# Layer-0 attention: input loads and output-weight preparation spread over the step loop, with extra warm-up matmuls

A Trainium2 kernel in raw Bass, reviewed for correctness before it was run.

## The reference

~~~python
import numpy as np
import jax
import jax.numpy as jnp
def _softmax(x, axis=-1):
    return jax.nn.softmax(x, axis=axis)
def _gelu(x):
    return jax.nn.gelu(x, approximate=True)
def _silu(x):
    return jax.nn.silu(x)
def _sigmoid(x):
    return jax.nn.sigmoid(x)
def _layernorm(x, axis=-1, eps=1e-05):
    m = jnp.mean(x, axis=axis, keepdims=True)
    v = jnp.var(x, axis=axis, keepdims=True)
    return (x - m) / jnp.sqrt(v + eps)
def _scatter_add(tgt, idx, src, axis=0):
    return tgt.at[idx].add(src)
def _segment_sum(src, seg, n):
    return jax.ops.segment_sum(src, seg, n)
kernel_name = 'mk_prb_d2_jaxref_r4_36f51a'
def setup_inputs(seed: int=0):
    np.random.seed(seed)
    _w = jnp.asarray
    def _L0_attn_setup():
        import jax, jax.numpy as jnp
        import numpy as np
        DIM = 512
        N_HEADS = 32
        N_KV_HEADS = 8
        ROPE_THETA = 10000.0
        def _rope(x, theta):
            B, N, H, D = x.shape
            freq = theta ** (-(jnp.arange(D // 2, dtype=jnp.float32) * (2.0 / D)))
            phase = jnp.arange(N, dtype=jnp.float32)[:, None] * freq[None, :]
            c = jnp.cos(phase)[None, :, None, :]
            s = jnp.sin(phase)[None, :, None, :]
            x0, x1 = (x[..., 0::2], x[..., 1::2])
            return jnp.stack([x0 * c - x1 * s, x0 * s + x1 * c], axis=-1).reshape(B, N, H, D)
        key = jax.random.key(seed)
        k0, k1, k2, k3, k4 = jax.random.split(key, 5)
        B, N = (2, 256)
        kv_dim = DIM // (N_HEADS // N_KV_HEADS)
        return {'x': jax.random.normal(k0, (B, N, DIM), jnp.float32), 'wq': jax.random.normal(k1, (DIM, DIM), jnp.float32) * 0.02, 'wk': jax.random.normal(k2, (DIM, kv_dim), jnp.float32) * 0.02, 'wv': jax.random.normal(k3, (DIM, kv_dim), jnp.float32) * 0.02, 'wo': jax.random.normal(k4, (DIM, DIM), jnp.float32) * 0.02}
    _L0_attn_in = _L0_attn_setup()
    def _L0_ffn_setup():
        import jax, jax.numpy as jnp
        import numpy as np
        D_MODEL = 512
        D_EXPERT = 2048
        EPS = 1e-08
        def ternary_quant(w):
            scale = jnp.mean(jnp.abs(w)) + EPS
            q = jnp.clip(jnp.round(w / scale), -1.0, 1.0) * scale
            return w + jax.lax.stop_gradient(q - w)
        key = jax.random.key(seed)
        k_x, k_up, k_gate, k_down = jax.random.split(key, 4)
        std_in = 1.0 / np.sqrt(D_MODEL)
        std_exp = 1.0 / np.sqrt(D_EXPERT)
        return {'x': jax.random.normal(k_x, (4, 512, D_MODEL), dtype=jnp.float32), 'W_up': jax.random.normal(k_up, (D_EXPERT, D_MODEL), dtype=jnp.float32) * std_in, 'W_gate': jax.random.normal(k_gate, (D_EXPERT, D_MODEL), dtype=jnp.float32) * std_in, 'W_down': jax.random.normal(k_down, (D_MODEL, D_EXPERT), dtype=jnp.float32) * std_exp}
    _L0_ffn_in = _L0_ffn_setup()
    def _L1_attn_setup():
        import jax, jax.numpy as jnp
        import numpy as np
        DIM = 512
        key = jax.random.key(seed)
        ks = jax.random.split(key, 9)
        scale = 1.0 / np.sqrt(DIM)
        x = jax.random.normal(ks[0], (4, 1024, DIM), dtype=jnp.float32)
        def lin(kw, kb):
            W = jax.random.uniform(kw, (DIM, DIM), jnp.float32, -scale, scale)
            b = jax.random.uniform(kb, (DIM,), jnp.float32, -scale, scale)
            return (W, b)
        Wq, bq = lin(ks[1], ks[2])
        Wk, bk = lin(ks[3], ks[4])
        Wv, bv = lin(ks[5], ks[6])
        Wg, bg = lin(ks[7], ks[8])
        return {'x': x, 'Wq': Wq, 'bq': bq, 'Wk': Wk, 'bk': bk, 'Wv': Wv, 'bv': bv, 'Wg': Wg, 'bg': bg}
    _L1_attn_in = _L1_attn_setup()
    def _L1_ffn_setup():
        import jax, jax.numpy as jnp
        import numpy as np
        N_HEAD = 16
        N_EMBD = 512
        R = 8
        HEAD_DIM = N_EMBD // N_HEAD
        D_STD = HEAD_DIM - R
        THRESHOLD = 0.1
        B, T = (4, 256)
        key = jax.random.key(seed)
        k1, k2, k3, k4, k5 = jax.random.split(key, 5)
        fused_dim = 2 * N_HEAD * D_STD + N_EMBD + 2 * N_HEAD * R
        x = jax.random.normal(k1, (B, T, N_EMBD), dtype=jnp.float32)
        Wa = jax.random.normal(k2, (N_EMBD, fused_dim), dtype=jnp.float32) * 0.02
        Wp = jax.random.normal(k3, (N_EMBD, N_EMBD), dtype=jnp.float32) * 0.02
        w_std = jax.random.uniform(k4, (N_HEAD,), dtype=jnp.float32, minval=0.3, maxval=0.7)
        w_rec = jax.random.uniform(k5, (N_HEAD,), dtype=jnp.float32)
        return {'x': x, 'Wa': Wa, 'Wp': Wp, 'w_std': w_std, 'w_rec': w_rec}
    _L1_ffn_in = _L1_ffn_setup()
    _d = {'L0_attn_x': _L0_attn_in['x'], 'L0_attn_wq': _L0_attn_in['wq'], 'L0_attn_wk': _L0_attn_in['wk'], 'L0_attn_wv': _L0_attn_in['wv'], 'L0_attn_wo': _L0_attn_in['wo'], 'L0_ffn_W_up': _L0_ffn_in['W_up'], 'L0_ffn_W_gate': _L0_ffn_in['W_gate'], 'L0_ffn_W_down': _L0_ffn_in['W_down'], 'L1_attn_Wq': _L1_attn_in['Wq'], 'L1_attn_bq': _L1_attn_in['bq'], 'L1_attn_Wk': _L1_attn_in['Wk'], 'L1_attn_bk': _L1_attn_in['bk'], 'L1_attn_Wv': _L1_attn_in['Wv'], 'L1_attn_bv': _L1_attn_in['bv'], 'L1_attn_Wg': _L1_attn_in['Wg'], 'L1_attn_bg': _L1_attn_in['bg'], 'L1_ffn_Wa': _L1_ffn_in['Wa'], 'L1_ffn_Wp': _L1_ffn_in['Wp'], 'L1_ffn_w_std': _L1_ffn_in['w_std'], 'L1_ffn_w_rec': _L1_ffn_in['w_rec']}
    _x0 = _d['L0_attn_x']
    _d['L0_attn_x'] = jax.random.normal(jax.random.fold_in(jax.random.key(seed), 1), (1, 2048, 512), dtype=_x0.dtype)
    del _x0
    return _d
def reference(L0_attn_x, L0_attn_wq, L0_attn_wk, L0_attn_wv, L0_attn_wo, L0_ffn_W_up, L0_ffn_W_gate, L0_ffn_W_down, L1_attn_Wq, L1_attn_bq, L1_attn_Wk, L1_attn_bk, L1_attn_Wv, L1_attn_bv, L1_attn_Wg, L1_attn_bg, L1_ffn_Wa, L1_ffn_Wp, L1_ffn_w_std, L1_ffn_w_rec):
    def _L0_attn_ref(x, wq, wk, wv, wo):
        import jax, jax.numpy as jnp
        import numpy as np
        DIM = 512
        N_HEADS = 32
        N_KV_HEADS = 8
        ROPE_THETA = 10000.0
        def _rope(x, theta):
            B, N, H, D = x.shape
            freq = theta ** (-(jnp.arange(D // 2, dtype=jnp.float32) * (2.0 / D)))
            phase = jnp.arange(N, dtype=jnp.float32)[:, None] * freq[None, :]
            c = jnp.cos(phase)[None, :, None, :]
            s = jnp.sin(phase)[None, :, None, :]
            x0, x1 = (x[..., 0::2], x[..., 1::2])
            return jnp.stack([x0 * c - x1 * s, x0 * s + x1 * c], axis=-1).reshape(B, N, H, D)
        B, N, D = x.shape
        H, J = (N_HEADS, N_KV_HEADS)
        hd = D // H
        q = (x @ wq).reshape(B, N, H, hd)
        k = (x @ wk).reshape(B, N, J, hd)
        v = (x @ wv).reshape(B, N, J, hd)
        q = _rope(q, ROPE_THETA)
        k = _rope(k, ROPE_THETA)
        rep = H // J
        k = jnp.repeat(k, rep, axis=2)
        v = jnp.repeat(v, rep, axis=2)
        q = q.transpose(0, 2, 1, 3)
        k = k.transpose(0, 2, 1, 3)
        v = v.transpose(0, 2, 1, 3)
        scores = jnp.einsum('bhqd,bhkd->bhqk', q, k) / jnp.sqrt(jnp.float32(hd))
        causal = jnp.tril(jnp.ones((N, N), dtype=bool))
        scores = jnp.where(causal[None, None], scores, -jnp.inf)
        weight = jax.nn.softmax(scores, axis=-1)
        out = jnp.einsum('bhqk,bhkd->bhqd', weight, v)
        out = out.transpose(0, 2, 1, 3).reshape(B, N, D)
        return out @ wo
    def _L0_ffn_ref(x, W_up, W_gate, W_down):
        import jax, jax.numpy as jnp
        import numpy as np
        D_MODEL = 512
        D_EXPERT = 2048
        EPS = 1e-08
        def ternary_quant(w):
            scale = jnp.mean(jnp.abs(w)) + EPS
            q = jnp.clip(jnp.round(w / scale), -1.0, 1.0) * scale
            return w + jax.lax.stop_gradient(q - w)
        wu = ternary_quant(W_up)
        wg = ternary_quant(W_gate)
        wd = ternary_quant(W_down)
        up = jnp.einsum('bsd,ed->bse', x, wu)
        gate = jnp.einsum('bsd,ed->bse', x, wg)
        hidden = jax.nn.silu(up) * gate
        return jnp.einsum('bse,de->bsd', hidden, wd)
    def _L1_attn_ref(x, Wq, bq, Wk, bk, Wv, bv, Wg, bg):
        import jax, jax.numpy as jnp
        import numpy as np
        DIM = 512
        q = jnp.einsum('bsd,ed->bse', x, Wq) + bq
        k = jnp.einsum('bsd,ed->bse', x, Wk) + bk
        v = jnp.einsum('bsd,ed->bse', x, Wv) + bv
        g = jax.nn.sigmoid(jnp.einsum('bsd,ed->bse', x, Wg) + bg)
        kv_state = jnp.cumsum(k * v, axis=1)
        return q * kv_state * g
    def _L1_ffn_ref(x, Wa, Wp, w_std, w_rec):
        import jax, jax.numpy as jnp
        import numpy as np
        N_HEAD = 16
        N_EMBD = 512
        R = 8
        HEAD_DIM = N_EMBD // N_HEAD
        D_STD = HEAD_DIM - R
        THRESHOLD = 0.1
        B, T = (4, 256)
        Bx, Tx, C = x.shape
        H, D, Ds, r = (N_HEAD, HEAD_DIM, D_STD, R)
        s_std = jnp.sqrt(jnp.clip(w_std, 1e-08, None))
        s_rec = jnp.sqrt(jnp.clip(w_rec, 1e-08, None))
        col_scale = jnp.concatenate([jnp.repeat(s_std, Ds), jnp.repeat(s_std, Ds), jnp.ones((C,), dtype=x.dtype), jnp.repeat(s_rec, r), jnp.repeat(s_rec, r)])
        Wb = Wa * col_scale[None, :]
        fused = x @ Wb
        q_std_end = H * Ds
        k_std_end = q_std_end + H * Ds
        v_end = k_std_end + C
        q_low_end = v_end + H * r
        def heads(t, d):
            return t.reshape(Bx, Tx, H, d).transpose(0, 2, 1, 3)
        Q_std = heads(fused[..., :q_std_end], Ds)
        K_std = heads(fused[..., q_std_end:k_std_end], Ds)
        V = heads(fused[..., k_std_end:v_end], D)
        Q_low = heads(fused[..., v_end:q_low_end], r)
        K_low = heads(fused[..., q_low_end:], r)
        use_ra = (w_rec > THRESHOLD)[None, :, None, None]
        q_tail = jnp.where(use_ra, K_low, Q_low)
        k_tail = jnp.where(use_ra, Q_low, K_low)
        Qf = jnp.concatenate([Q_std, q_tail], axis=-1)
        Kf = jnp.concatenate([K_std, k_tail], axis=-1)
        scale = 1.0 / jnp.sqrt(jnp.asarray(D, dtype=x.dtype))
        scores = jnp.einsum('bhtd,bhsd->bhts', Qf, Kf) * scale
        causal = jnp.tril(jnp.ones((Tx, Tx), dtype=bool))
        scores = jnp.where(causal[None, None], scores, jnp.finfo(scores.dtype).min)
        attn = jax.nn.softmax(scores, axis=-1)
        out = jnp.einsum('bhts,bhsd->bhtd', attn, V)
        y = out.transpose(0, 2, 1, 3).reshape(Bx, Tx, C)
        return y @ Wp
    x = L0_attn_x
    xn = _layernorm(x, axis=-1)
    x = x + _L0_attn_ref(xn, L0_attn_wq, L0_attn_wk, L0_attn_wv, L0_attn_wo) + _L0_ffn_ref(xn, L0_ffn_W_up, L0_ffn_W_gate, L0_ffn_W_down)
    xn = _layernorm(x, axis=-1)
    x = x + _L1_attn_ref(xn, L1_attn_Wq, L1_attn_bq, L1_attn_Wk, L1_attn_bk, L1_attn_Wv, L1_attn_bv, L1_attn_Wg, L1_attn_bg) + _L1_ffn_ref(xn, L1_ffn_Wa, L1_ffn_Wp, L1_ffn_w_std, L1_ffn_w_rec)
    return x
_drawn_inputs = setup_inputs
def setup_inputs(seed=0):
    import zlib
    import numpy as np
    out = dict(_drawn_inputs(seed))
    spreads = {}
    factors = {'L0_attn_wq': 8.0,
     'L0_attn_wk': 8.0,
     'L0_attn_wv': 3.101,
     'L0_attn_wo': 3.234,
     'L1_attn_bg': 5.586,
     'L1_ffn_Wa': 8.0,
     'L1_ffn_Wp': 8.0,
     'L1_ffn_w_std': 8.0,
     'L1_ffn_w_rec': 8.0}
    for name, (base, spread) in spreads.items():
        noise = np.random.default_rng([zlib.crc32(name.encode()), seed]).standard_normal(out[name].shape)
        drawn = base * np.exp(spread * noise) if base else spread * noise
        out[name] = jnp.asarray(drawn.astype(out[name].dtype))
    for name, factor in factors.items():
        out[name] = (out[name] * factor).astype(out[name].dtype)
    return out
~~~

## The kernel before

This version passed the check below.

Parts that the change does not touch are left out, as marked.

~~~python
from contextlib import ExitStack
import numpy as np
import concourse.bass as bass
from concourse import mybir
F32 = mybir.dt.float32
F32R = mybir.dt.float32r
ALU = mybir.AluOpType
ACT = mybir.ActivationFunctionType
AX = mybir.AxisListType
P = 128
TOK = 2048
DIM = 512
KT = DIM // P
EXPERT = 2048
QT = TOK // P
CH = 512
NCH = TOK // CH
TPC = CH // P
NEG = -3.0e38
MASKED = -2.0 ** 127
LN_EPS = 1e-5
QUANT_EPS = 1e-8
THRESHOLD = 0.1
# ... lines 24 to 28 left out
def layernorm_steps(c, X, xh, xl, xc, sq, std, rstd, mean, var, ones_mean, eps, S):
# ... lines 30 to 66 left out
    def act_high(act):
        act.wait_ge(S["scaled"], c + 1)
        act.activation(xh[:, :, chunk(c)], xc[:, :, :], ACT.Copy).then_inc(S["high"], 1)
    def dve_low(dve):
        dve.wait_ge(S["high"], c + 1)
        dve.tensor_tensor(xl[:, :, chunk(c)], xc[:, :, :], xh[:, :, chunk(c)].bitcast(F32),
                          ALU.subtract).then_inc(S["low"], 1)
    return dict(mean=pe_mean, centre=dve_centre, square=act_square, var=pe_var, root=act_root,
                scale=dve_scale, high=act_high, low=dve_low)
def product(pe, out, wh, wl, xh, xl):
    for k in range(KT):
        pe.matmul(out, wh(k), xh(k), start=k == 0, stop=False)
# ... lines 79 to 81 left out
LN_SEMS = ("mean", "centred", "squared", "var", "root", "inverse", "scaled", "high", "low")
def project0(nc, keep, done_with, A, X, xh, xl, ones_mean, eps, D):
    with ExitStack() as ctx:
        def sb(n, shape, dt=F32):
            return ctx.enter_context(nc.sbuf_tensor(f"p0_{n}", shape, dt))
        def psum(n, shape):
            return ctx.enter_context(nc.psum_tensor(f"p0_{n}", shape, F32))
        def sem(n):
            done_with.append(keep.enter_context(nc.semaphore(f"p0_{n}")))
            return done_with[-1]
        COLS = QK0 + P
        PIECE = 1024
        NO = 3
# ... lines 95 to 110 left out
        S = {n: sem(n) for n in LN_SEMS}
# ... lines 112 to 143 left out
        def _(sp):
            def load_rope(c):
                sp.dma_start(rope[c % 2][:, :, :], D["rope"][:, :, chunk(c)]).then_inc(rope_in[c % 2], 16)
            for c in range(NCH):
                sp.dma_start(X[:, :, chunk(c)], D["x"].rearrange("(k p) n -> p k n", p=P)[:, :, chunk(c)])\
                    .then_inc(S["x_in"][c], 16)
                for k in ([2 * c, 2 * c + 1] if c < 2 else []):
                    if k >= 2:
                        sp.wait_ge(w_low, k - 1)
                    sp.dma_start(w_raw[k % 2][:, :], D["w0"][k * P:(k + 1) * P, :]).then_inc(w_in[k], 16)
                if c == 0:
                    sp.dma_start(sign[:, :], D["sign"]).then_inc(sign_in, 16)
# ... lines 156 to 189 left out
        def _(pe):
            L = [layernorm_steps(c, X, xh, xl, xc, sq, std, rstd, mean, var, ones_mean, eps, S) for c in range(NCH)]
# ... lines 192 to 201 left out
            L[0]["var"](pe)
            pe.wait_ge(w_low, KT)
            for c in range(NCH):
                if c + 1 < NCH:
# ... lines 206 to 220 left out
        def _(act):
            L = [layernorm_steps(c, X, xh, xl, xc, sq, std, rstd, mean, var, ones_mean, eps, S) for c in range(NCH)]
            def load_piece(n):
                act.dma_start(piece[n % 2][:, :], w_piece(n)).then_inc(piece_in[n % 2], 16)
            def abs_piece(n):
                act.wait_ge(piece_in[n % 2], 16 * (n // 2 + 1))
                act.activation(piece[n % 2][:, :], piece[n % 2][:, :], ACT.Abs,
                               accum_out=parts[:, n // 8, n % 8:n % 8 + 1]).then_inc(summed, 1)
                if n + 2 < n_pieces:
                    act.wait_ge(summed, n + 1)
                    load_piece(n + 2)
            def high(n):
                act.wait_ge(rotated, n + 1)
                if n >= NO:
                    act.wait_ge(out_done[n % NO], out_after[n - NO])
                act.activation(oh[n % NO][:, :], rot[n % 2][:, :], ACT.Copy).then_inc(high_done, 1)
            load_piece(0)
            load_piece(1)
            L[0]["square"](act)
            for k in range(KT):
                act.wait_ge(w_in[k], 16)
                act.activation(wh[:, k, :], w_raw[k % 2][:, :], ACT.Copy).then_inc(w_high, 1)
                if k == 0:
                    L[0]["root"](act)
# ... lines 245 to 268 left out
        def _(dve):
            L = [layernorm_steps(c, X, xh, xl, xc, sq, std, rstd, mean, var, ones_mean, eps, S) for c in range(NCH)]
# ... lines 271 to 296 left out
            for k in range(KT):
                dve.wait_ge(w_high, k + 1)
                dve.tensor_tensor(wl[:, k, :], w_raw[k % 2][:, :], wh[:, k, :].bitcast(F32), ALU.subtract)\
                    .then_inc(w_low, 1)
                if k == 0:
                    L[0]["scale"](dve)
# ... lines 303 to 325 left out
STEPS = len(PASS2_STEPS)
# ... lines 327 to 333 left out
def attention(nc, shared, name, cfg, D, n_layer, neg_ident, mask, X, w_d):
    HG, VH, DH, VW, SCALE = (cfg[k] for k in ("HG", "VH", "DH", "VW", "SCALE"))
    GROUPS, HALVES = cfg["GROUPS"], cfg["HALVES"]
    q_d, k_d, v_d, o_d, z_d, m_d = (D[f"{x}{n_layer}"] for x in "qkvozm")
    PAIRS = HG // 2
    KC = 3 * DH
    KM = KC + 2
    ROWS = P // HALVES
    ONES0 = KC // 32 * 32
    CT = P // HG
    VD = CT // 2
    NQ = 5
    NE = 6
    NZ = 4
    Z_LOAD, Z_DELAY = 4, 10
    ROWS_F = HG * TPC
    ZN = HG * CH // P
    GK = GROUPS // KT
    HT = GK * HG
    RUNS = [(c, g) for c in range(NCH) for g in range(GROUPS)]
    CHUNK_BLOCKS = [[(i, kc) for i in range(TPC * c, TPC * (c + 1)) for kc in range(c + 1) if i * P > kc * CH] + [(None, c)]
                    for c in range(NCH)]
    BLOCKS = [(b, i, kc, p) for b, (c, g) in enumerate(RUNS) for i, kc in CHUNK_BLOCKS[c] for p in range(PAIRS)]
    FIRST_BLOCK, LAST_BLOCK = {}, {}
# ... lines 358 to 360 left out
    STEP_LIST = [(b, t) for b, (c, g) in enumerate(RUNS) for t in range(TPC * (c + 1))]
    STEPS0 = len(STEP_LIST)
    FIRST_STEP = [STEP_LIST.index((b, 0)) for b in range(len(RUNS))]
    LAST_STEP = {(FIRST_STEP + [STEPS0])[b + 1] - 1: b for b in range(len(RUNS))}
    PHASE = [FIRST_STEP[c * GROUPS] for c in range(NCH)] + [STEPS0]
    FLIP_AT = {LAST_BLOCK[b] + 1 + 2 * PAIRS: b for b in range(len(RUNS))}
    Z_OUT = Z_DELAY + 1
    PREP = Z_OUT + 3
    PREP_AT = {FIRST_STEP[c * GROUPS + GK * (k + 1) - 1] + TPC * (c + 1) - 1 + PREP: (c, k)
               for c in range(NCH) for k in range(KT)}
    OUT_STEP = {PHASE[c + 1] + PREP + 6 + 2 * m: (c, m) for c in range(NCH - 1) for m in range(KT)}
    PART_STEP = {STEPS0 - 12 + KT * k + m: (k, m) for k in range(KT - 1) for m in range(KT)}
    def issued(s):
        c = sum(s >= at for at in PHASE[1:NCH])
        done = (s - PHASE[c]) / (PHASE[c + 1] - PHASE[c])
        ahead = LEAD0 + TPC * (c + done if c < NCH - 1 else c)
        return int(PAIRS * (s + 1 + ahead))
    LAST_TICK = max(FLIP_AT)
    TICKS = {-1: range(0, PAIRS * LEAD0)}
    for s in range(STEPS0):
        TICKS[s] = range(TICKS[s - 1].stop, max(TICKS[s - 1].stop, issued(s)))
    SLOT = {}
# ... lines 383 to 390 left out
    with ExitStack() as ctx:
        def sb(n, shape, dt=F32):
            return ctx.enter_context(nc.sbuf_tensor(f"{name}_{n}", shape, dt))
        def psum(n, shape):
            return ctx.enter_context(nc.psum_tensor(f"{name}_{n}", shape, F32))
# ... lines 396 to 426 left out
        inverse = sem("inverse")
        w_in, w_high, w_low = [sem(f"w_in{i}") for i in range(2)], sem("w_high"), sem("w_low")
        raw_in, normed, o_high, o_low = sem("raw_in"), sem("normed"), sem("o_high"), sem("o_low")
        part_out, last_out = sem("part_out"), sem("last_out")
        K_LOADS = 16 * 3 * HALVES
        FIRST_G = 2
        block = ctx.enter_context(nc.Block())
        @block.sync
        def _(sp):
            def load_k(c, g0, g1, landed):
                for n, part in enumerate((0, 1, 0)):
                    for e in range(HALVES):
                        if n == 2 and e == 0:
                            sp.wait_ge(blank, 2 * (c + 1))
                        r0 = e * ROWS + n * DH
                        sp.dma_start(k_st[r0:r0 + DH, g0:g1, chunk(c)].bitcast(F32),
                                     k_d[part, g0:g1].rearrange("g r n -> r g n")[:, :, chunk(c)]).then_inc(landed, 16)
            def load_q(b):
                c, g = RUNS[b]
                q_heads = q_d[:, g * HG:(g + 1) * HG].rearrange("s (p e) r n -> e s r p n", e=HALVES)
                for n, part in enumerate((0, 0, 1)):
                    for e in range(HALVES):
                        r0 = e * ROWS + n * DH
                        sp.dma_start(q_st[b % NQ][r0:r0 + DH, :, :].bitcast(F32), q_heads[e, part][:, :, chunk(c)])\
                            .then_inc(q_in[b % NQ], 16)
            def load_v(c):
                sp.dma_start(v_st[:, :, TPC * c:TPC * (c + 1), :].rearrange("p g t w -> p g (t w)"),
                             v_d.rearrange("g p f -> p g f")[:, :, TPC * VW * c:TPC * VW * (c + 1)]).then_inc(v_in[c], 16)
            def put_rows(f):
# ... lines 456 to 461 left out
                for e in range(HALVES):
                    r0 = e * ROWS + KC
                    sp.dma_start(q_st[f % NQ][r0:r0 + 2, :, :].bitcast(F32), m_half[e]).then_inc(rows_in[f % NQ], 16)
            def store(b):
                c, g = RUNS[b]
# ... lines 467 to 481 left out
            def load_output(c, k):
# ... lines 483 to 487 left out
                else:
                    sp.wait_ge(w_low, KT)
                sp.dma_start(o_raw[:, :], o_d[k * HT:(k + 1) * HT, 0:VD, chunk(c)]).then_inc(raw_in, 16)
                sp.dma_start(z_raw[:, :], z_d[k * HT:(k + 1) * HT, chunk(c)].unsqueeze(1).to_broadcast([HT, VD, CH]))\
                    .then_inc(raw_in, 16)
            load_q(0)
            load_k(0, 0, FIRST_G, k_in[NCH])
            load_q(1)
            load_k(0, FIRST_G, GROUPS, k_in[0])
            for b in range(2, NQ):
                load_q(b)
            load_v(0)
            load_k(1, 0, GROUPS, k_in[1])
            load_v(1)
            for k in range(KT):
                if k >= 2:
                    sp.wait_ge(w_low, k - 1)
                sp.dma_start((o_raw, z_raw)[k % 2][:, :], w_d[k * P:(k + 1) * P, :]).then_inc(w_in[k % 2], 16)
            for s in range(-1, STEPS0 + PREP + 1):
                for n in TICKS.get(s, ()):
                    if n in FLIP_AT:
                        put_rows(FLIP_AT[n])
                if s - 1 in LAST_STEP and LAST_STEP[s - 1] + NQ < len(RUNS):
                    b = LAST_STEP[s - 1]
                    sp.wait_ge(scores2, s * HG)
                    load_q(b + NQ)
                if s - 2 in LAST_STEP:
                    store(LAST_STEP[s - 2])
                if s - 1 in (PHASE[1], PHASE[2]):
                    c = PHASE.index(s - 1) + 1
                    load_k(c, 0, GROUPS, k_in[c])
                    load_v(c)
                if s - Z_LOAD in LAST_STEP:
                    load_sums(LAST_STEP[s - Z_LOAD])
                if s - Z_OUT in LAST_STEP:
                    store_sums(LAST_STEP[s - Z_OUT])
                if s in PREP_AT:
                    load_output(*PREP_AT[s])
            for b in range(2):
                sp.wait_ge(stored[b], 16 * len(RUNS) // 2)
            for b in range(NZ):
                sp.wait_ge(z_out[b], 16 * len(RUNS) // NZ)
        @block.gpsimd
        def _(pool):
# ... lines 532 to 542 left out
            for j in range(NCH * KT):
                k = j % KT
                pool.wait_ge(raw_in, 32 * (j + 1))
                pool.tensor_tensor(o_raw[:, :], o_raw[:, :], z_raw[:, :], ALU.mult).then_inc(normed, 1)
                pool.wait_ge(o_high, j + 1)
                pool.tensor_tensor(ol[:, k, :], o_raw[:, :], oh[:, k, :].bitcast(F32), ALU.subtract).then_inc(o_low, 1)
        @block.scalar
        def _(act):
            def stage(b):
                act.wait_ge(pv_done, FIRST_STEP[b] + TPC * (RUNS[b][0] + 1))
                if b >= 2:
                    act.wait_ge(stored[b % 2], 16 * (b // 2))
                act.activation(o_sb[b % 2][:, :], ps_o[:, :], ACT.Copy).then_inc(staged, 1)
            def high(c, k):
                j = c * KT + k
                act.wait_ge(normed, j + 1)
                if c > 0:
                    act.wait_ge(scores1, SLOT["out", (c - 1, KT - 1)] + 1)
                act.activation(oh[:, k, :], o_raw[:, :], ACT.Copy).then_inc(o_high, 1)
            for k in range(KT):
                act.wait_ge(w_in[k % 2], 16 * (k // 2 + 1))
                act.activation(wh[:, k, :], (o_raw, z_raw)[k % 2][:, :], ACT.Copy).then_inc(w_high, 1)
            for s, (b, t) in enumerate(STEP_LIST):
                c, g = RUNS[b]
                if s - 2 in LAST_STEP:
                    stage(LAST_STEP[s - 2])
                if s - 4 in PREP_AT:
                    high(*PREP_AT[s - 4])
                off = open_col(c, t)
                for h in range(HG):
                    n = s * HG + h
                    unit = s * PAIRS + h // 2
                    act.wait_ge(scores2, n + 1)
                    if h % 2 == 0 and unit >= NE:
                        act.wait_ge(pv_done, (unit - NE) // PAIRS + 1)
                    act.activation(ex[unit % NE][:, h % 2, off:CH], ps_s[n % 3][:, off:CH], ACT.Exp, scale=SCALE)\
                        .then_inc(exp_done, 1)
            stage(len(RUNS) - 1)
# ... lines 581 to 584 left out
        def _(pe):
            def max_scores(n):
# ... lines 587 to 589 left out
                if n == FIRST_BLOCK[b]:
                    pe.wait_ge(q_in[b % NQ], K_LOADS * (b // NQ + 1))
                    if b == 0:
                        pe.wait_ge(k_in[NCH], K_LOADS)
                    elif b == FIRST_G:
                        pe.wait_ge(k_in[0], K_LOADS)
                    elif g == 0:
                        pe.wait_ge(k_in[c], K_LOADS)
                if m >= 2:
                    pe.wait_ge(taken1, m - 1)
# ... lines 600 to 618 left out
                            mm = pe.matmul(cols, sel[r0:r0 + ROWS, part, :], low_q[r0:r0 + ROWS, :, :],
                                           start=False, stop=part == HALVES - 1)
                mm.then_inc(scores1, 1)
            def flip(f):
                m = SLOT["flip", f]
                pe.wait_ge(part_max, f + 1)
                pe.wait_ge(taken1, m - 1)
                pe.matmul(ps_1[m % 2][0:ROWS_F, 0, 0:P], mx[f % 2][:, :, :].rearrange("p h i -> p (h i)"),
                          neg_ident[:, :], start=True, stop=True).then_inc(scores1, 1)
            def add_k(out, c, k, m, start, stop):
                cols = slice(m * P, (m + 1) * P)
                pe.matmul(out, wh[:, k, cols], oh[:, k, :], start=start, stop=False)
                pe.matmul(out, wh[:, k, cols], ol[:, k, :], start=False, stop=False)
                return pe.matmul(out, wl[:, k, cols], oh[:, k, :], start=False, stop=stop)
            def output(c, m):
                slot = SLOT["out", (c, m)]
                if (c, m) == (0, 0):
                    pe.wait_ge(w_low, KT)
                pe.wait_ge(o_low, KT * (c + 1))
                pe.wait_ge(taken1, slot - 1)
# ... lines 639 to 641 left out
            def scores(s, h):
# ... lines 643 to 649 left out
                pe.matmul(ps_s[n % 3][:, off:CH], k_st[r0:r0 + KM, g, t * P:(t + 1) * P],
                          q_st[b % NQ][r0:r0 + KM, h // HALVES, off:CH], start=True, stop=True).then_inc(scores2, 1)
            def scores_gathered(s, p):
                b, t = STEP_LIST[s]
# ... lines 654 to 672 left out
            def times_v(s, c0, c1):
# ... lines 674 to 692 left out
                if c1 == CH:
                    mm.then_inc(pv_done, 1)
            def spin(out, count):
                for _ in range(count):
                    pe.matmul(out, mask["k"][0][:, 0, :], k_st[:, 0, 0:CH], start=True, stop=True)
            pe.wait_ge(part_init, 4)
            for n in TICKS[-1]:
                if n in FLIP_AT:
                    flip(FLIP_AT[n])
                max_scores(n)
                if n >= TICKS[-1].stop - 4:
                    if n == TICKS[-1].stop - 4:
                        pe.wait_ge(blank, 2)
                        pe.wait_ge(k_in[0], K_LOADS)
                    spin(ps_s[0][:, :], 3)
            for s, (b, t) in enumerate(STEP_LIST):
                c, g = RUNS[b]
                if t == 0:
                    pe.wait_ge(rows_in[b % NQ], 16 * HALVES * (b // NQ + 1))
                ticks = TICKS[s]
                for p in range(PAIRS):
                    mine = ticks[len(ticks) * p // PAIRS:len(ticks) * (p + 1) // PAIRS]
                    if gathered(c, t):
                        scores_gathered(s, p)
# ... lines 717 to 738 left out
            for m in range(KT):
                add_k(ps_1[m // 2][:, m % 2, :], NCH - 1, KT - 1, m, False, True).then_inc(last_out, 1)
        @block.vector
        def _(dve):
            dve.memset(k_st[ONES0:ONES0 + 32, :, chunk(0)].bitcast(F32), 1.0).then_inc(blank, 1)
            for part in mx_part:
                dve.memset(part[:, :, :, :], NEG).then_inc(part_init, 1)
            for n, low in (("k", low_k), ("q", low_q)):
                dve.tensor_copy(low[:, :, :], mask[n][1][:, :].unsqueeze(1).to_broadcast([P, TPC, P // HALVES]))\
                    .then_inc(part_init, 1)
            dve.wait_ge(part_init, 4)
            def maxima(n):
# ... lines 751 to 757 left out
                if i is not None:
                    w = min(CH, i * P - kc * CH)
                    dve.tensor_reduce(part[:, 2 * p:2 * p + 2, i - TPC * c, kc], bank[:, :, 0:w], AX.X, ALU.max).then_inc(taken1, 1)
                else:
                    dve.tensor_reduce(part[:, 2 * p:2 * p + 2, :, NCH],
# ... lines 763 to 783 left out
            def invert(b):
# ... lines 785 to 787 left out
                dve.reciprocal(zr[b % NZ][:, :], z[b % NZ][:, :]).then_inc(inverse, 1)
            def low_weight(k):
                dve.wait_ge(w_high, k + 1)
                dve.tensor_tensor(wl[:, k, :], (o_raw, z_raw)[k % 2][:, :], wh[:, k, :].bitcast(F32), ALU.subtract)\
                    .then_inc(w_low, 1)
            for s in range(-1, STEPS0 + Z_DELAY + 1):
                for n in TICKS.get(s, ()):
                    if n in FLIP_AT:
                        take_rows(FLIP_AT[n])
                    if n < len(BLOCKS):
                        maxima(n)
                        b = BLOCKS[n][0]
                        if LAST_BLOCK[b] == n:
                            whole_max(b, n)
                if s in OUT_STEP:
                    add_output(*OUT_STEP[s])
                if s == -1:
                    for k in range(KT):
                        low_weight(k)
                if s - Z_DELAY in LAST_STEP:
                    invert(LAST_STEP[s - Z_DELAY])
            for m in range(KT):
                dve.wait_ge(last_out, m + 1)
                last = dve.tensor_tensor(X[:, m, chunk(NCH - 1)], X[:, m, chunk(NCH - 1)], ps_1[m // 2][:, m % 2, :], ALU.add)
            last.then_inc(part_out, 1)
            dve.wait_ge(part_out, 1)
def attention_two(nc, shared, name, cfg, D, n_layer, neg_ident, mask):
    HG, DH, SCALE, GROUPS = (cfg[k] for k in ("HG", "DH", "SCALE", "GROUPS"))
    q_d, k_d, v_d, o_d, s_d, z_d, m_d = (D[f"{x}{n_layer}"] for x in "qkvoszm")
    LEAD1 = 24
    KC = 3 * DH
    KM = KC + 2
    OR = HG * DH
    NS = 3
    NE = 8
    NZ = 4
    Z_AFTER, Z_LOAD, Z_DELAY = 6, 12, 22
    ROWS_F = HG * TPC
    ZN = HG * CH // P
    BLOCKS = [(g, i, kc) for g in range(GROUPS) for i in range(QT) for kc in range(i // TPC + 1)]
    LAST_BLOCK = {(g, i // TPC): n for n, (g, i, kc) in enumerate(BLOCKS)}
    FLIP_AT = {n + 3: f for f, n in enumerate(sorted(LAST_BLOCK.values()))}
    STEP_LIST = [(g, c, t) for g in range(GROUPS) for c, t in PASS2_STEPS]
    LAST_STEP = {s: (g, c) for s, (g, c, t) in enumerate(STEP_LIST) if t == TPC * c + TPC - 1}
    SUMS_AT = {s + Z_AFTER + LEAD1: g * NCH + c for s, (g, c) in LAST_STEP.items()}
    END = len(STEP_LIST) + Z_AFTER
# ... lines 834 to 839 left out
    SUMS_ENTRY = {j: sums_entry(n) for n, j in SUMS_AT.items()}
    def slots(s):
        return range(0, LEAD1) if s < 0 else range(s + LEAD1, s + LEAD1 + 1)
    with ExitStack() as ctx:
        def sb(n, shape, dt=F32):
            return ctx.enter_context(nc.sbuf_tensor(f"{name}_{n}", shape, dt))
        def psum(n, shape):
            return ctx.enter_context(nc.psum_tensor(f"{name}_{n}", shape, F32))
# ... lines 848 to 880 left out
        PIECES = 7
        LOADS = 16 * (PIECES - 1)
        block = ctx.enter_context(nc.Block())
        @block.sync
        def _(sp):
            def load(g, pieces):
# ... lines 887 to 894 left out
                for n in pieces:
                    if n < PIECES - 1:
                        sp.dma_start(*moves[n]).then_inc(landed[s], 16)
                    else:
                        sp.dma_start(v_st[s][:, :, :, :].rearrange("p h t w -> p (h t w)"), v_d[g]).then_inc(v_landed[s], 16)
            def put_rows(f, n):
# ... lines 901 to 903 left out
                for part in range(2):
                    sp.dma_start(m_d[f, part], rows[b][part][:, :].bitcast(F32)).then_inc(rows_out[b], 16)
                sp.wait_ge(rows_out[b], 32 * (f // 2 + 1))
                sp.dma_start(q_st[s][KC:KM, :, c * CH:(c + 1) * CH].bitcast(F32),
# ... lines 908 to 949 left out
            for b in range(2):
                sp.wait_ge(stored[b], 16 * NCH * GROUPS // 2)
            for b in range(NZ):
                sp.wait_ge(z_out[b], 16 * NCH * GROUPS // NZ)
        @block.gpsimd
        def _(pool):
# ... lines 956 to 983 left out
        def _(act):
            def take_o(g, c, d, odd):
# ... lines 986 to 991 left out
                part, tile = (ps_o[OR:P, c0:CH], o_odd[j % 2]) if odd else (ps_o[0:OR, :], o_even[j % 2])
                act.activation(tile[:, c0:CH], part, ACT.Copy).then_inc(taken_o, 1)
            for s, (g, c, t) in enumerate(STEP_LIST):
                off = first_col(c, t)
# ... lines 996 to 1009 left out
        def _(pe):
            sel, low_q = mask["q"]
            sel, low_k = mask["k"]
            def max_scores(n):
# ... lines 1014 to 1017 left out
                if (i, kc) == (0, 0):
                    pe.wait_ge(landed[s], LOADS * (g // NS + 1))
                if m >= 2:
                    pe.wait_ge(taken1, m - 1)
# ... lines 1022 to 1072 left out
            def entries(n):
# ... lines 1074 to 1077 left out
                if n < len(BLOCKS):
                    max_scores(n)
            def spin(count, out):
                for _ in range(count):
                    pe.matmul(out, sel[:, 0, :], k_st[0][:, 0, 0:CH], start=True, stop=True)
# ... lines 1083 to 1099 left out
        def _(dve):
# ... lines 1101 to 1103 left out
            def maxima(n):
# ... lines 1105 to 1107 left out
                dve.wait_ge(scores1, m + 1)
                dve.tensor_reduce(mx_part[:, :, i, kc], ps_1[m % 2][:, :, 0:w], AX.X, ALU.max).then_inc(taken1, 1)
            def whole_max(g, c, n):
                f = g * NCH + c
# ... lines 1112 to 1124 left out
            def take_sums(n):
                j, m = SUMS_AT[n], sums_entry(n)
                dve.wait_ge(scores1, m + 1)
                if j >= 2:
                    dve.wait_ge(z_stored[j % 2], 16 * HG * (j // 2))
                dve.tensor_copy(z_sb[j % 2][:, :], ps_1[m % 2][0:OR, 0, :]).then_inc(taken1, 1)
            def add_ex(s):
                g, c, t = STEP_LIST[s]
# ... lines 1133 to 1163 left out
def ternary_mlp(nc, keep, done_with, A, X, xh, xl, ones_mean, D):
    with ExitStack() as ctx:
        def sb(n, shape, dt=F32):
            return ctx.enter_context(nc.sbuf_tensor(f"mlp_{n}", shape, dt))
        def psum(n, shape):
            return ctx.enter_context(nc.psum_tensor(f"mlp_{n}", shape, F32))
        def sem(n):
            return keep.enter_context(nc.semaphore(f"mlp_{n}"))
        QUARTERS, ET = 4, EXPERT // P // 4
        STEPS_Q = NCH * ET
# ... lines 1174 to 1199 left out
        LEAD = 2
        MAT_Q = 3
# ... lines 1202 to 1256 left out
        def _(act):
            act.sem_inc(silu_done, LEAD)
            act.wait_ge(scale, 4)
            with act.Fori(0, QUARTERS // 2) as it:
                for b in range(2):
                    q = it * 2 + b
                    for n in range(STEPS_Q):
# ... lines 1264 to 1269 left out
                        act.wait_ge(down_done, q * STEPS_Q + (n - 1 + LEAD))
                        act.activation(hh[n % 2][:, :], hid[n % 2][:, :], ACT.Copy).then_inc(high_done, 1)
        @block.vector
        def _(dve):
# ... lines 1274 to 1319 left out
def project_out(nc, shared, name, heads, X, o_d, z_d, w_d, y_d):
    with ExitStack() as ctx:
        def sb(n, shape, dt=F32):
            return ctx.enter_context(nc.sbuf_tensor(f"{name}_{n}", shape, dt))
        def sem(n):
            return shared(f"po_{n}")
        HT = heads // KT
# ... lines 1327 to 1332 left out
        ps = ctx.enter_context(nc.psum_tensor(f"{name}_ps", [P, 2, KT, CH], F32))
# ... lines 1334 to 1341 left out
        def _(sp):
            sp.dma_start(w_raw[:, :, :], w_d.rearrange("(k p) n -> p k n", p=P)).then_inc(w_in, 16)
            for c in range(NCH):
                if c >= 2:
# ... lines 1346 to 1357 left out
        def _(act):
            act.wait_ge(w_in, 16)
            act.activation(wh[:, :, :], w_raw[:, :, :], ACT.Copy).then_inc(w_high, 1)
            for c in range(NCH):
                act.wait_ge(normed, c + 1)
                if c >= 2:
                    act.wait_ge(y_done, c - 1)
                act.activation(oh[c % 2][:, :, :], o[c % 2][:, :, :], ACT.Copy).then_inc(high_done, 1)
        @block.vector
        def _(dve):
            def add(c):
                dve.wait_ge(y_done, c + 1)
                dve.tensor_tensor(X[:, :, chunk(c)], X[:, :, chunk(c)], ps[:, c % 2, :, :], ALU.add).then_inc(added, 1)
            dve.wait_ge(w_high, 1)
            dve.tensor_tensor(wl[:, :, :], w_raw[:, :, :], wh[:, :, :].bitcast(F32), ALU.subtract).then_inc(w_low, 1)
            for c in range(NCH):
                dve.wait_ge(o_in[c], 16 * (KT + 1))
# ... lines 1375 to 1382 left out
        def _(pe):
            pe.wait_ge(w_low, 1)
            for c in range(NCH):
                pe.wait_ge(low_done, c + 1)
# ... lines 1387 to 1393 left out
def gated_cumsum(nc, keep, X, xh, xl, ones_mean, eps, D):
    with ExitStack() as ctx:
        def sb(n, shape, dt=F32):
            return ctx.enter_context(nc.sbuf_tensor(f"gc_{n}", shape, dt))
        def psum(n, shape):
            return ctx.enter_context(nc.psum_tensor(f"gc_{n}", shape, F32))
        def sem(n):
            return keep.enter_context(nc.semaphore(f"gc_{n}"))
        MAPS = 4
        NB = 6
        xc, sq = sb("xc", [P, KT, CH]), sb("sq", [P, KT, CH])
        std, rstd = sb("std", [P, CH]), sb("rstd", [P, CH])
        HK = KT // 2
        PIECES = MAPS * 2
# ... lines 1408 to 1420 left out
        S = {n: sem(n) for n in LN_SEMS}
# ... lines 1422 to 1434 left out
        def _(sp):
            for n in range(PIECES):
                j, k0 = n // 2, n % 2 * HK
                if n >= 2:
                    sp.wait_ge(w_low, n - 1)
                sp.dma_start(w_raw[n % 2][:, :, :], D["wl1"][j, k0 * P:(k0 + HK) * P, :].rearrange("(k p) n -> p k n", p=P))\
                    .then_inc(w_in[n], 16)
                if n == 1:
                    sp.dma_start(bias[:, :, :], D["bias"]).then_inc(bias_in, 16)
        @block.tensor
        def _(pe):
            L = [layernorm_steps(c, X, xh, xl, xc, sq, std, rstd, mean, var, ones_mean, eps, S) for c in range(NCH)]
# ... lines 1447 to 1452 left out
            for n, (c, m) in enumerate(units):
# ... lines 1454 to 1458 left out
                for j in range(MAPS):
                    freed(n * MAPS + j)
                    if n == 0:
                        pe.wait_ge(w_low, 2 * (j + 1))
                    product(pe, bank[(n * MAPS + j) % NB][:, :], lambda k: wh[:, j, k, cols],
                            lambda k: wl[:, j, k, cols], lambda k: xh[:, k, chunk(c)],
# ... lines 1465 to 1468 left out
        def _(act):
            L = [layernorm_steps(c, X, xh, xl, xc, sq, std, rstd, mean, var, ones_mean, eps, S) for c in range(NCH)]
            for n in range(PIECES):
# ... lines 1472 to 1476 left out
                if n == 4:
                    L[0]["high"](act)
                act.wait_ge(w_in[n], 16)
                act.activation(wh[:, j, k0:k0 + HK, :], w_raw[n % 2][:, :, :], ACT.Copy).then_inc(w_high, 1)
            act.wait_ge(bias_in, 16)
            for n, (c, m) in enumerate(units):
# ... lines 1483 to 1499 left out
        def _(dve):
            L = [layernorm_steps(c, X, xh, xl, xc, sq, std, rstd, mean, var, ones_mean, eps, S) for c in range(NCH)]
            dve.memset(all_one[:, :], 1.0).then_inc(ready, 1)
            dve.memset(carry[:, :], 0.0).then_inc(ready, 1)
            for n in range(PIECES):
# ... lines 1505 to 1509 left out
                if n == 4:
                    L[0]["low"](dve)
                dve.wait_ge(w_high, n + 1)
                dve.tensor_tensor(wl[:, j, k0:k0 + HK, :], w_raw[n % 2][:, :, :], wh[:, j, k0:k0 + HK, :].bitcast(F32),
                                  ALU.subtract).then_inc(w_low, 1)
            dve.wait_ge(ready, 2)
            dve.wait_ge(bias_in, 16)
# ... lines 1517 to 1550 left out
def project1(nc, keep, reused, xh, xl, D):
    with ExitStack() as ctx:
        def sb(n, shape, dt=F32):
            return ctx.enter_context(nc.sbuf_tensor(f"p1_{n}", shape, dt))
        def psum(n, shape):
            return ctx.enter_context(nc.psum_tensor(f"p1_{n}", shape, F32))
        def sem(n):
            return keep.enter_context(nc.semaphore(f"p1_{n}"))
        H, DH, TAIL = 16, 32, 8
        NO, NB = 4, 4
# ... lines 1561 to 1588 left out
        def _(sp):
# ... lines 1590 to 1592 left out
            for i in (2, 0, 1):
                sp.dma_start(w[i][:, :, :], D["wa"].rearrange("(k p) n -> p k n", p=P)[:, :, i * DIM:(i + 1) * DIM])\
                    .then_inc(w_in[i], 16)
            vd = D["v1"].rearrange("g p (h t w) -> p g h t w", h=2, t=QT)
            for t in range(QT):
# ... lines 1598 to 1612 left out
        def _(act):
            act.wait_ge(w_in[2], 16)
            act.activation(wh[2][:, :, :], w[2][:, :, :], ACT.Copy).then_inc(w_high, 1)
            act.wait_ge(prep, 1)
            act.activation(roots[:, :, :], clipped[:, :, :], ACT.Sqrt).then_inc(rooted, 1)
            for t in range(QT):
                if t == QT // 2:
                    act.wait_ge(tails, 6)
                    for i in range(2):
                        act.activation(wh[i][:, :, :], w[i][:, :, :], ACT.Copy).then_inc(w_high, 1)
                act.wait_ge(v_mapped, t + 1)
                if t >= 2:
# ... lines 1625 to 1627 left out
            for n in range(len(tiles)):
                act.wait_ge(mapped, n + 1)
                if n >= NO:
                    act.wait_ge(out_done[n % NO], 32 * (n // NO))
                act.activation(oh[n % NO][:, :], bank[n % NB][:, :], ACT.Copy).then_inc(high_done, 1)
        @block.vector
        def _(dve):
            def low(i):
                dve.tensor_tensor(wl[i][:, :, :], w[i][:, :, :], wh[i][:, :, :].bitcast(F32), ALU.subtract)\
                    .then_inc(w_low, 1)
            dve.wait_ge(w_high, 1)
            low(2)
            dve.wait_ge(gains_in, 16)
# ... lines 1641 to 1650 left out
            for i in range(2):
                dve.wait_ge(w_in[i], 16)
                dve.tensor_tensor(w[i][:, :, :], w[i][:, :, :], col[:, :, :].rearrange("p h d -> p (h d)").unsqueeze(1)
                                  .to_broadcast([P, KT, DIM]), ALU.mult).then_inc(scaled, 1)
# ... lines 1655 to 1663 left out
            for i in range(2):
                dve.wait_ge(w_high, i + 2)
                low(i)
            for n in range(len(tiles)):
# ... lines 1668 to 1671 left out
        def _(pe):
            pe.wait_ge(w_low, 1)
            for t in range(QT):
                if t >= 2:
# ... lines 1676 to 1687 left out
def build(nc, D):
    def scratch(name, shape):
        D[name] = nc.dram_tensor(name, shape, F32, kind="Internal").ap()
    for n, cfg in enumerate((ATTN0, ATTN1)):
        G, HG = cfg["GROUPS"], cfg["HG"]
# ... lines 1693 to 1700 left out
    with ExitStack() as keep, ExitStack() as ctx:
        def sb(n, shape, dt=F32):
            return ctx.enter_context(nc.sbuf_tensor(n, shape, dt))
        reused = {}
        def shared(n):
            if n not in reused:
                reused[n] = keep.enter_context(nc.semaphore(n))
            return reused[n]
        X = sb("X", [P, KT, TOK])
        ones_mean, eps = sb("ones_mean", [P, P]), sb("eps", [P, 1])
        neg_ident = sb("neg_ident", [P, P])
        A = {"abs_sums": sb("abs_sums", [P, 3])}
        H = P // 2
# ... lines 1714 to 1718 left out
        filled, shaped, copied = (keep.enter_context(nc.semaphore(n)) for n in ("filled", "shaped", "copied"))
        with ExitStack() as first:
            tiles = (sel, after, before, sel_k, sel_q, half_k, half_q)
            raw = [first.enter_context(nc.sbuf_tensor(f"raw_mask{i}", t.shape, F32)) for i, t in enumerate(tiles)]
# ... lines 1723 to 1763 left out
        with ExitStack() as inner:
            xh = inner.enter_context(nc.sbuf_tensor("xh0", [P, KT, TOK], F32R))
            xl = inner.enter_context(nc.sbuf_tensor("xl0", [P, KT, TOK], F32R))
# ... lines 1767 to 1771 left out
        with ExitStack() as inner:
            xh = inner.enter_context(nc.sbuf_tensor("xh1", [P, KT, TOK], F32R))
            xl = inner.enter_context(nc.sbuf_tensor("xl1", [P, KT, TOK], F32R))
# ... lines 1775 to 1778 left out
def rope_tables():
# ... lines 1780 to 1782 left out
    return np.ascontiguousarray(np.tile(table, (P // 8, 1, 1)))
def kernel(**inputs):
# ... lines 1785 to 1815 left out
    D = {n[3:]: nc.dram_tensor(n, v.shape, mybir.dt.from_np(v.dtype), kind="ExternalInput").ap()
         for n, v in arrays.items()}
    D["out"] = nc.dram_tensor("out_0", (DIM, TOK), F32, kind="ExternalOutput").ap()
# ... lines 1819 to 1822 left out
~~~

## The change

The change shortens the start of the first attention by issuing only the loads that the first blocks need before the step loop. The later key and value chunks and the output weight are then brought in at chosen steps through `K_STEP` and `W_STEP`, and `load_v(0)` and the last early query run at step −1. The high/low split of the output weight moves into the loop as well: the load is at step s, the ScalarE copy two steps later and the VectorE subtraction three steps later. Dummy matmuls after each flip (`WARM`) and a longer `SPIN` keep the tensor engine's clock up while it would otherwise idle.

~~~diff
--- before.py
+++ after.py
@@ -342,8 +342,10 @@
     ONES0 = KC // 32 * 32
     CT = P // HG
     VD = CT // 2
     NQ = 5
+    WARM = (8, 10, 3, 0)
+    SPIN = 4
     NE = 6
     NZ = 4
     Z_LOAD, Z_DELAY = 4, 10
     ROWS_F = HG * TPC
@@ -367,8 +369,10 @@
     Z_OUT = Z_DELAY + 1
     PREP = Z_OUT + 3
     PREP_AT = {FIRST_STEP[c * GROUPS + GK * (k + 1) - 1] + TPC * (c + 1) - 1 + PREP: (c, k)
                for c in range(NCH) for k in range(KT)}
+    K_STEP = {PHASE[c - 1] + 1 + 2 * n: (c, n) for c in range(1, NCH) for n in range(4)}
+    W_STEP = {10 + 4 * k: k for k in range(KT)}
     OUT_STEP = {PHASE[c + 1] + PREP + 6 + 2 * m: (c, m) for c in range(NCH - 1) for m in range(KT)}
     PART_STEP = {STEPS0 - 12 + KT * k + m: (k, m) for k in range(KT - 1) for m in range(KT)}
     def issued(s):
         c = sum(s >= at for at in PHASE[1:NCH])
@@ -432,10 +436,11 @@
         FIRST_G = 2
         block = ctx.enter_context(nc.Block())
         @block.sync
         def _(sp):
-            def load_k(c, g0, g1, landed):
-                for n, part in enumerate((0, 1, 0)):
+            def load_k(c, g0, g1, landed, parts=range(3)):
+                for n in parts:
+                    part = (0, 1, 0)[n]
                     for e in range(HALVES):
                         if n == 2 and e == 0:
                             sp.wait_ge(blank, 2 * (c + 1))
                         r0 = e * ROWS + n * DH
@@ -493,31 +498,34 @@
             load_q(0)
             load_k(0, 0, FIRST_G, k_in[NCH])
             load_q(1)
             load_k(0, FIRST_G, GROUPS, k_in[0])
-            for b in range(2, NQ):
+            for b in range(2, NQ - 1):
                 load_q(b)
-            load_v(0)
-            load_k(1, 0, GROUPS, k_in[1])
-            load_v(1)
-            for k in range(KT):
-                if k >= 2:
-                    sp.wait_ge(w_low, k - 1)
-                sp.dma_start((o_raw, z_raw)[k % 2][:, :], w_d[k * P:(k + 1) * P, :]).then_inc(w_in[k % 2], 16)
             for s in range(-1, STEPS0 + PREP + 1):
                 for n in TICKS.get(s, ()):
                     if n in FLIP_AT:
                         put_rows(FLIP_AT[n])
+                if s == -1:
+                    load_v(0)
+                    load_q(NQ - 1)
                 if s - 1 in LAST_STEP and LAST_STEP[s - 1] + NQ < len(RUNS):
                     b = LAST_STEP[s - 1]
                     sp.wait_ge(scores2, s * HG)
                     load_q(b + NQ)
                 if s - 2 in LAST_STEP:
                     store(LAST_STEP[s - 2])
-                if s - 1 in (PHASE[1], PHASE[2]):
-                    c = PHASE.index(s - 1) + 1
-                    load_k(c, 0, GROUPS, k_in[c])
-                    load_v(c)
+                if s in K_STEP:
+                    c, n = K_STEP[s]
+                    if n < 3:
+                        load_k(c, 0, GROUPS, k_in[c], [n])
+                    else:
+                        load_v(c)
+                if s in W_STEP:
+                    k = W_STEP[s]
+                    if k >= 2:
+                        sp.wait_ge(w_low, k - 1)
+                    sp.dma_start((o_raw, z_raw)[k % 2][:, :], w_d[k * P:(k + 1) * P, :]).then_inc(w_in[k % 2], 16)
                 if s - Z_LOAD in LAST_STEP:
                     load_sums(LAST_STEP[s - Z_LOAD])
                 if s - Z_OUT in LAST_STEP:
                     store_sums(LAST_STEP[s - Z_OUT])
@@ -552,23 +560,25 @@
                 act.wait_ge(pv_done, FIRST_STEP[b] + TPC * (RUNS[b][0] + 1))
                 if b >= 2:
                     act.wait_ge(stored[b % 2], 16 * (b // 2))
                 act.activation(o_sb[b % 2][:, :], ps_o[:, :], ACT.Copy).then_inc(staged, 1)
+            def high_weight(k):
+                act.wait_ge(w_in[k % 2], 16 * (k // 2 + 1))
+                act.activation(wh[:, k, :], (o_raw, z_raw)[k % 2][:, :], ACT.Copy).then_inc(w_high, 1)
             def high(c, k):
                 j = c * KT + k
                 act.wait_ge(normed, j + 1)
                 if c > 0:
                     act.wait_ge(scores1, SLOT["out", (c - 1, KT - 1)] + 1)
                 act.activation(oh[:, k, :], o_raw[:, :], ACT.Copy).then_inc(o_high, 1)
-            for k in range(KT):
-                act.wait_ge(w_in[k % 2], 16 * (k // 2 + 1))
-                act.activation(wh[:, k, :], (o_raw, z_raw)[k % 2][:, :], ACT.Copy).then_inc(w_high, 1)
             for s, (b, t) in enumerate(STEP_LIST):
                 c, g = RUNS[b]
                 if s - 2 in LAST_STEP:
                     stage(LAST_STEP[s - 2])
                 if s - 4 in PREP_AT:
                     high(*PREP_AT[s - 4])
+                if s - 2 in W_STEP:
+                    high_weight(W_STEP[s - 2])
                 off = open_col(c, t)
                 for h in range(HG):
                     n = s * HG + h
                     unit = s * PAIRS + h // 2
@@ -624,8 +634,9 @@
                 pe.wait_ge(part_max, f + 1)
                 pe.wait_ge(taken1, m - 1)
                 pe.matmul(ps_1[m % 2][0:ROWS_F, 0, 0:P], mx[f % 2][:, :, :].rearrange("p h i -> p (h i)"),
                           neg_ident[:, :], start=True, stop=True).then_inc(scores1, 1)
+                spin(ps_1[m % 2][:, 1, :], WARM[RUNS[f][0]])
             def add_k(out, c, k, m, start, stop):
                 cols = slice(m * P, (m + 1) * P)
                 pe.matmul(out, wh[:, k, cols], oh[:, k, :], start=start, stop=False)
                 pe.matmul(out, wh[:, k, cols], ol[:, k, :], start=False, stop=False)
@@ -703,9 +714,9 @@
                 if n >= TICKS[-1].stop - 4:
                     if n == TICKS[-1].stop - 4:
                         pe.wait_ge(blank, 2)
                         pe.wait_ge(k_in[0], K_LOADS)
-                    spin(ps_s[0][:, :], 3)
+                    spin(ps_s[0][:, :], SPIN)
             for s, (b, t) in enumerate(STEP_LIST):
                 c, g = RUNS[b]
                 if t == 0:
                     pe.wait_ge(rows_in[b % NQ], 16 * HALVES * (b // NQ + 1))
@@ -800,11 +811,10 @@
                         if LAST_BLOCK[b] == n:
                             whole_max(b, n)
                 if s in OUT_STEP:
                     add_output(*OUT_STEP[s])
-                if s == -1:
-                    for k in range(KT):
-                        low_weight(k)
+                if s - 3 in W_STEP:
+                    low_weight(W_STEP[s - 3])
                 if s - Z_DELAY in LAST_STEP:
                     invert(LAST_STEP[s - Z_DELAY])
             for m in range(KT):
                 dve.wait_ge(last_out, m + 1)
~~~

## The check

The check is the build for the chip, then a run in the instruction-level simulator with its race detector on. The run must end, and the outputs must be finite and agree with the reference within bounds. The ways it can end:

A. it passes
B. a data race: two accesses to the same memory (SBUF, PSUM or DRAM) that nothing orders, a PSUM bank conflict among them
C. a semaphore race: a wait that different increments can meet, or an increment or clear that is not ordered with a wait and can change what the wait sees
D. deadlock or hang: instructions wait on each other for ever, whether the build finds the cycle, the simulator stops, or the run times out
E. NaN or inf turns up in an output or on the way
F. wrong values: finite, but they differ from the reference by more than the check allows
G. a read of memory that was never written or still holds another tile's data, or an access out of bounds
H. the build refuses the kernel: no space, an operand or instruction that the hardware rules do not allow, or a check of the builder such as low-precision accumulation
I. the chip stops the program with an error

## The review, before the run

**Sizes.** `z_raw` is filled from `[HT, VD, CH]` and must cover 128 partitions. `HT * VD` is `GROUPS/KT * HG * (P/HG)/2`, which is 16·GROUPS, so GROUPS = 8 and `GK` = 2. With a head width of 16, HG = 4. Runs of chunk c take 4(c+1) steps, so `PHASE` = [0, 32, 96, 192, 320].

**Output weight staging: least trust.** `o_raw` and `z_raw` serve both the weight rows and the later output tiles. All four weight loads used to be queued before SP's loop. Now `W_STEP = {10 + 4 * k: k ...}` puts the loads at SP steps 10, 14, 18 and 22. ScalarE copies at 12, 16, 20 and 24, and VectorE subtracts at 13, 17, 21 and 25.

The first output tile is placed by `PREP_AT`. `PREP` = `Z_OUT + 3` = 14. For (c, k) = (0, 0) the run index is GK·1 − 1 = 1 and `FIRST_STEP[1]` = 4, so the key is 4 + 4 − 1 + 14 = 21.

At step 21 SP calls `load_output(0, 0)`. Part of its body is hidden. The visible `else: sp.wait_ge(w_low, KT)` can only be the first-tile branch, because no earlier tile exists whose `o_low` could be awaited. SP therefore waits there for `w_low` ≥ 4.

The fourth `w_low` increment comes from `low_weight(3)`, which waits for `w_high` ≥ 4. That needs `high_weight(3)`, which does `act.wait_ge(w_in[1], 32)`. The second 16 on `w_in[1]` comes from the k = 3 load, which SP issues in iteration 22, one iteration after the wait that blocks it.

Only SP issues that load, so the cycle closes: SP waits at 21, ScalarE at 24 and VectorE at 25. `w_low` can reach only 3. PE then starves, since the exponentials and later query loads stop. No timing can break the cycle. Dropping the wait would not help either, because `load_output` would then overwrite staging tiles still used for the weights.

**Earlier weight waits.** At step 18 SP waits for `w_low` ≥ 1, which VectorE supplies at step 13 from the load at 10. Steps 10, 14 and 18 do not form this cycle.

**Key and value chunks.** `K_STEP` gives 1, 3, 5, 7 for chunk 1, then 33 to 39 and 97 to 103. Three calls with `[n]` still add 3·HALVES·16 = `K_LOADS` to `k_in[c]`. The `blank` wait stays with n = 2, before the rows that overlay the ones block. Chunks occupy separate columns, so nothing live is overwritten.

**Moved q and v loads.** `load_q(NQ - 1)` now follows the `put_rows` calls of step −1. That is safe if the opening ticks do not need run 4 before their last flip. `LEAD0` is hidden, so this is a small second deadlock risk.

**Flip spin.** It writes `ps_1[m % 2][:, 1, :]` while VectorE may read `ps_1[m % 2][0:ROWS_F, 0, 0:P]`. Each `CH` fp32 row is 2 KiB, so these are different banks and do not meet the bank × quadrant collision rule of the Trainium skill's PSUM page. `pe.wait_ge(taken1, m - 1)` has already retired slot m − 2. The next writer is PE itself, with `start=True`.

Its operand `k_st[:, 0, 0:CH]` landed under `k_in[NCH]`, which block 0 awaited. Those loads follow `blank` ≥ 2, so the ones rows are written too. `spin` is defined before `flip` is called, and a count of 0 is harmless.

**Numerics.** The products and their order do not change. Spin results are never read.

**Chances.** A 3%, B 2%, C 1%, D 91%, E 0.5%, F 1%, G 1%, H 0.5%, I 0%.

Forecast: D

## The result

The version deadlocked.

~~~text
DeadlockException: Deadlock detected!
simulate(): machine quiescent with 57 timeline(s) still parked — deadlock:
  core 0 I-16887: parked on SemWait { wait: SyncWait { sync_type: semaphore, id: 173, ant_name: Some("at_scores1"), wait_mode: sem_ge_imm, wait_value: Some(91), wait_reg: None }, receive_overhead_ns: 7 }
  core 0 I-16889: parked on DeviceAcquire { device: Engine { engine: DVE, component: WAIT_STAGE }, role: OTHER, parts: DeviceParts { mask: 65535, mode: 0 } }
  core 0 I-16891: parked on DeviceAcquire { device: Engine { engine: DVE, component: WAIT_STAGE }, role: OTHER, parts: DeviceParts { mask: 65535, mode: 0 } }
  core 0 I-16893: parked on DeviceAcquire { device: Engine { engine: DVE, component: WAIT_STAGE }, role: OTHER, parts: DeviceParts { mask: 65535, mode: 0 } }
  core 0 I-16895: parked on DeviceAcquire { device: Engine { engine: DVE, component: WAIT_STAGE }, role: OTHER, parts: DeviceParts { mask: 65535, mode: 0 } }
  core 0 I-3171: parked on SemWait { wait: SyncWait { sync_type: semaphore, id: 202, ant_name: Some("at_w_low"), wait_mode: sem_ge_imm, wait_value: Some(4), wait_reg: None }, receive_overhead_ns: 0 }
  core 0 I-3761: parked on SemWait { wait: SyncWait { sync_type: semaphore, id: 203, ant_name: Some("at_raw_in"), wait_mode: sem_ge_imm, wait_value: Some(32), wait_reg: None }, receive_overhead_ns: 35 }
  core 0 I-3763: parked on DeviceAcquire { device: Engine { engine: Pool, component: WAIT_STAGE }, role: OTHER, parts: DeviceParts { mask: 65535, mode: 0 } }
  core 0 I-3765: parked on DeviceAcquire { device: Engine { engine: Pool, component: WAIT_STAGE }, role: OTHER, parts: DeviceParts { mask: 65535, mode: 0 } }
  core 0 I-3767: parked on DeviceAcquire { device: Engine { engine: Pool, component: WAIT_STAGE }, role: OTHER, parts: DeviceParts { mask: 65535, mode: 0 } }
  core 0 I-3769: parked on DeviceAcquire { device: Engine { engine: Pool, component: WAIT_STAGE }, role: OTHER, parts: DeviceParts { mask: 65535, mode: 0 } }
  core 0 I-3771: parked on DeviceAcquire { device: Engine { engine: Pool, component: WAIT_STAGE }, role: OTHER, parts: DeviceParts { mask: 65535, mode: 0 } }
  core 0 I-3773: parked on DeviceAcquire { device: Engine { engine: Pool, component: WAIT_STAGE }, role: OTHER, parts: DeviceParts { mask: 65535, mode: 0 } }
  core 0 I-3775: parked on DeviceAcquire { device: Engine { engine: Pool, component: WAIT_STAGE }, role: OTHER, parts: DeviceParts { mask: 65535, mode: 0 } }
  core 0 I-3777: parked on DeviceAcquire { device: Engine { engine: Pool, component: WAIT_STAGE }, role: OTHER, parts: DeviceParts { mask: 65535, mode: 0 } }
[cut]
~~~

## The repair

A later version passed the same check. Against the failing version:

~~~diff
--- before.py
+++ after.py
@@ -365,19 +365,19 @@
     FIRST_STEP = [STEP_LIST.index((b, 0)) for b in range(len(RUNS))]
     LAST_STEP = {(FIRST_STEP + [STEPS0])[b + 1] - 1: b for b in range(len(RUNS))}
     PHASE = [FIRST_STEP[c * GROUPS] for c in range(NCH)] + [STEPS0]
     FLIP_AT = {LAST_BLOCK[b] + 1 + 2 * PAIRS: b for b in range(len(RUNS))}
     Z_OUT = Z_DELAY + 1
     PREP = Z_OUT + 3
     PREP_AT = {FIRST_STEP[c * GROUPS + GK * (k + 1) - 1] + TPC * (c + 1) - 1 + PREP: (c, k)
                for c in range(NCH) for k in range(KT)}
     K_STEP = {PHASE[c - 1] + 1 + 2 * n: (c, n) for c in range(1, NCH) for n in range(4)}
-    W_STEP = {10 + 4 * k: k for k in range(KT)}
+    W_STEP = {4 + 3 * k: k for k in range(KT)}
     OUT_STEP = {PHASE[c + 1] + PREP + 6 + 2 * m: (c, m) for c in range(NCH - 1) for m in range(KT)}
     PART_STEP = {STEPS0 - 12 + KT * k + m: (k, m) for k in range(KT - 1) for m in range(KT)}
     def issued(s):
         c = sum(s >= at for at in PHASE[1:NCH])
         done = (s - PHASE[c]) / (PHASE[c + 1] - PHASE[c])
         ahead = LEAD0 + TPC * (c + done if c < NCH - 1 else c)
         return int(PAIRS * (s + 1 + ahead))
     LAST_TICK = max(FLIP_AT)
     TICKS = {-1: range(0, PAIRS * LEAD0)}
~~~

## Why

**Code order first.** SP runs one in-order loop over `s`. In each trip the `if s in W_STEP:` branch comes before the `if s in PREP_AT:` branch, but an earlier trip comes before both branches of a later one.

With 32 heads in 8 groups, HG = 4 and `GK` = 2. The first output tile has the key `FIRST_STEP[1] + TPC - 1 + PREP` = 4 + 4 − 1 + 14 = 21. `W_STEP = {10 + 4 * k: k for k in range(KT)}` gives 10, 14, 18 and 22. So on SP the waiter, `load_output(0, 0)` in trip 21, stands before the holder, the weight load k = 3 in trip 22.

**The cycle.**
- `load_output` waits with `sp.wait_ge(w_low, KT)`, that is for 4.
- Each `low_weight` adds one to `w_low`. The fourth waits for `w_high` ≥ 4.
- That increment comes from `high_weight(3)`, which waits for `w_in[1]` ≥ 32.
- The second 16 on `w_in[1]` is the DMA that SP would issue in trip 22.

SP is held by a count that only its own later instruction can complete.

**The tool's lines.** The wait on `at_w_low` for 4 is SP's. SP's other printed waits on that semaphore are for 1 and 2. PE also waits for 4 in `output`, but `@block.sync` precedes every other engine's block, and I-3171 is numbered below Pool's I-3761.

Pool is parked on `at_raw_in` ≥ 32, its wait for j = 0. The two DMAs of the first output tile stand behind SP's wait, so they were never issued.

VectorE is parked on `at_scores1` ≥ 91 with later instructions queued behind it. This is a consequence. ScalarE cannot pass `high_weight(3)` at the top of its step 24, so the exponentials stop, PE runs out of free banks, and the score block that VectorE wants does not come.

**Why the earlier version passed.** It issued all four weight loads before SP's loop, and VectorE did all four subtractions in trip −1. No weight load stood behind the wait for 4 on SP.

**The repair.** One line changes: `W_STEP = {4 + 3 * k: k for k in range(KT)}`. The loads move to trips 4, 7, 10 and 13, the ScalarE copies to 6, 9, 12 and 15, and the subtractions to 7, 10, 13 and 16.

The last load now precedes trip 21 on SP. The staging guards are fed too: trip 10 needs the subtraction at 7, and trip 13 needs the one at 10. The wait itself is kept, so `load_output` still cannot overwrite `o_raw` or `z_raw` while weights are staged there. This cures the fault and does not merely silence the check.

`K_STEP`, the split `load_k`, the moved `load_v(0)` and `load_q(NQ - 1)`, `WARM` and `SPIN` all stay unchanged in the later version that passed. They have nothing to do with the fault.

**Not settled.** The listing is cut, so the places of ScalarE and PE are derived from the code and not shown. `LEAD0` and `SLOT` are not printed in full, so the trip in which VectorE stopped is open. How many of the first three subtractions had run is also not shown. A schedule such as 8 + 4k, whose last load falls in trip 20, would also remove this cycle by the same arithmetic (not run).

## On a chip

Yes, the chip would hang as well, because SP's queue order and the semaphore counts contain the cycle whatever the timing. This rests on the code and on the Trainium skill's page "Debugging Trainium Hangs", which lists an unsatisfiable set of semaphore waits among the causes of kernel hangs.

## The review in hindsight

The review was right, in letter and in cause. The deciding step was to turn both schedules into trip numbers on the same engine: "At step 21 SP calls `load_output(0, 0)`", set against the k = 3 load that "SP issues in iteration 22, one iteration after the wait that blocks it". It also drew the right branch of `load_output` from the visible `else:` and its wait, and the tool's wait for 4 on `at_w_low` bears that out.

One detail is off. The sentence "SP waits at 21, ScalarE at 24 and VectorE at 25" places VectorE in `low_weight(3)`. The tool shows it parked on `at_scores1` ≥ 91, so it had not got as far as that subtraction, though the trip may still be 25. The ticks come before `low_weight` in each VectorE trip, and PE starves once ScalarE stops, so VectorE could be caught earlier. This does not affect the cycle or the forecast.

## What to carry to other kernels

When work that used to be queued before a loop is spread over the loop's trips, list for the issuing engine the trip of each load and the trip of each wait that depends on it. On an in-order queue that also issues the loads, a wait for all N results must come after the issue of the Nth load; the engines in between have to be checked too. Two schedule tables built from different formulas should be evaluated to numbers and compared, because here 21 against 22 was the whole fault. When a deadlock listing shows many parked engines, look first for the wait whose increments lead back to the waiter's own later instructions.
